# A change to a kernel

A Trainium2 kernel in raw Bass. Each change is traced through the code before it is run; then its result is given, and at the end why.

## The inputs

From the reference program:

~~~python
kernel_name = 'mk_recurrent_d2_jaxref_r8_bc4d9f'
~~~

The reference program's inputs, by name, type and shape:

~~~text
L0_attn_x: float32 [16, 256, 128]
L0_attn_gamma: float32 [128]
L0_attn_w_q: float32 [128, 1024]
L0_attn_w_kv: float32 [128, 2048]
L0_attn_null_kv: float32 [16, 4, 64]
L0_attn_q_scale: float32 [64]
L0_attn_k_scale: float32 [64]
L0_attn_w_out: float32 [1024, 128]
L0_ffn_gate_W: float32 [128, 8]
L0_ffn_gate_b: float32 [8]
L0_ffn_W1: float32 [8, 128, 512]
L0_ffn_b1: float32 [8, 512]
L0_ffn_W2: float32 [8, 512, 128]
L0_ffn_b2: float32 [8, 128]
L1_attn_Wq: float32 [128, 128]
L1_attn_Wk: float32 [128, 128]
L1_attn_Wv: float32 [128, 128]
L1_attn_Wfc: float32 [128, 128]
L1_attn_bfc: float32 [128]
L1_attn_gamma: float32 [128]
L1_attn_beta: float32 [128]
L1_ffn_Wg: float32 [128, 8]
L1_ffn_W1: float32 [8, 128, 512]
L1_ffn_b1: float32 [8, 512]
L1_ffn_W2: float32 [8, 512, 128]
L1_ffn_b2: float32 [8, 128]
~~~

## The kernel

This version passes the check below. Parts that the changes do not touch are left out, as marked.

~~~python
import concourse.bass as bass
from concourse import mybir
from contextlib import ExitStack
F32, I32 = mybir.dt.float32, mybir.dt.int32
ACT, ALU, AX = mybir.ActivationFunctionType, mybir.AluOpType, mybir.AxisListType
NB, N, D = 16, 256, 128
P = 128
T = NB * N
NT = T // P
H, DH = 16, 64
HC = H // 2
NNULL = 2
E, DFF = 8, 512
FC = DFF // P
BLK = 128
DBL = 2 * BLK
CAP = 2 * 2 * T // E
UNITS_OF = ((T + E * (BLK - 1)) // BLK, (2 * T + E * (BLK - 1)) // BLK)
NSMALL = E + 1
NBIG = tuple((u - NSMALL) // 2 for u in UNITS_OF)
NBLK0, NBLK1 = (n + NSMALL for n in NBIG)
SMALL = tuple(tuple(range(n, n + NSMALL)) for n in NBIG)
SMALL_OF_FOUR = ((), ())
PERIOD = ((4, 11), (4, 27))
NOWN = (3, NSMALL)
PLACES = (tuple(j % 4 if j < 15 else (4, 5, 6, 3, 0, 1, 2, 4, 5)[j - 15] for j in range(NBIG[0] + NSMALL)),
          tuple(j % 4 if j < NBIG[1] else 4 + j - NBIG[1] for j in range(NBIG[1] + NSMALL)))
NPLACES = 4 + 1
AGAIN = (22, None)
assert all((u - NSMALL) % 2 == 0 for u in UNITS_OF) and (NBLK0, NBLK1) == (24, 40)
NOROWS0 = UNITS_OF[0] * BLK
SPAN, CENTRE = 2 * T + DBL, T
NOROWS = E * SPAN
NBUF = 4
# ... lines 35 to 40 left out
ROW = D + 1
FB = 5
NFILL = 12
FILL = 2 * ROW
YROWS = 64 * ROW
C_ID, C_TRI, C_NB, C_M1, C_W8, C_RS, C_THR, C_JJ = 0, 128, 256, 320, 576, 584, 840, 841
C_END = C_JJ + (NBLK1 + 1)
NPAIR = H // 2
# ... lines 49 to 58 left out
def ring_uses(g, part, more):
    return [u for u in RING_USES[g][part] if u[2] <= more]
def step_uses(b, g, part):
    more = min(2, NB - 1 - b) if isinstance(b, int) else 2
    extra = None
    if isinstance(b, int) and b >= FB + 2:
        extra = {(1, 1): ("xt", "wt"), (3, 1): ("lg", "fold")}.get((g, part))
    return ring_uses(g, part, more) + ([(extra[b == FB + 2], max(b - FB - 3, 0), 0)] if extra else [])
# ... lines 67 to 78 left out
def block_kernel(nc, a):
    xe = (nc.dram_tensor("expert_rows0", (NOROWS0 + DBL, ROW), F32).ap(), nc.dram_tensor("expert_rows1", (NOROWS + DBL, ROW), F32).ap())
    yt = (nc.dram_tensor("expert_out0", (T, D), F32).ap(), nc.dram_tensor("expert_out1", (YROWS, D), F32).ap())
    rdd = nc.dram_tensor("recip_rows", (H, N), F32).ap()
# ... lines 83 to 85 left out
    with ctx:
# ... lines 87 to 90 left out
        bank = [ctx.enter_context(nc.psum_tensor(f"bank{i}", [P, 512], F32)) for i in range(8)]
        RING, SBANK, TBANK, MISC, OB = bank[0:2], bank[2:4], bank[4:6], bank[6], bank[7]
        const = sb("const", [P, C_END])
        ident, tri = const[:, C_ID:C_ID + P], const[:, C_TRI:C_TRI + P]
# ... lines 95 to 99 left out
        XN = sb("XN", [P, NT, ROW])
        RA = sb("RA", [P, NT * D])
# ... lines 102 to 119 left out
        def take(n, rows=P):
            at[0] += n
            assert at[0] <= ARENA, at[0]
            return arena[0:rows, at[0] - n:at[0]]
# ... lines 124 to 126 left out
        qT = take(2 * HC * N).rearrange("p (i c n) -> p i c n", i=2, c=HC)
        kT = take(2 * HC * N).rearrange("p (i c n) -> p i c n", i=2, c=HC)
        alibi = take(H * N).rearrange("p (h n) -> p h n", h=H)
        wqkv = take(3 * H * DH)
        Vt = take(2 * 2 * H * DH).rearrange("p (i t n) -> p i t n", i=2, t=2)
        OT0 = take(NPAIR * N).rearrange("p (c n) -> p c n", c=NPAIR)
        OT1 = take(NPAIR * N).rearrange("p (c n) -> p c n", c=NPAIR)
        OT = (OT0, OT1)
# ... lines 135 to 139 left out
        rB = take(NPAIR * N).rearrange("p (c n) -> p c n", c=NPAIR)
        xa = take(2 * N).rearrange("p (i n) -> p i n", i=2)
        ss = take(64).rearrange("p (t n) -> p t n", t=2)
        rn = take(64).rearrange("p (t n) -> p t n", t=2)
        nw1, nw2, c15, mhalf = take(64), take(64), take(64), take(8)
        xh = take(64).rearrange("p (t n) -> p t n", t=2)
        nkT = take(2 * H)
        snr = take(64)
        nsn = take(128).rearrange("p (i n) -> p i n", i=2)
        nmn = take(64).rearrange("p (i n) -> p i n", i=2)
        nm = take(64).rearrange("p (i n) -> p i n", i=2)
        den = take(64).rearrange("p (i n) -> p i n", i=2)
        ntmp = take(64)
        pn = take(64)
        dsum = take(32)
        comb = take(96).rearrange("p (t n) -> p t n", t=2)
        cT = take(N, 48)
        attn_end = at[0]
        wqT = OT0[:, :, :].rearrange("p c n -> p (c n)")[:, 0:HC * P].rearrange("p (c n) -> p c n", c=HC)
        XN2 = [buf.rearrange("p (t n) -> p t n", n=D)[:, i] for buf in
               (Vt[:, 1].rearrange("p t n -> p (t n)"), OT1[:, :, :].rearrange("p c n -> p (c n)")) for i in range(NT // 2)]
        pre = rB[:, :, :].rearrange("p c n -> p (c n)")[:, 0:10 * NT].rearrange("p (i j n) -> p i j n", i=5, j=2)
        nkp = rB[:, :, :].rearrange("p c n -> p (c n)")[0:2 * H, 512:640]
        VE2, RSTD2, T3, T4, NMR2 = (pre[:, i] for i in range(5))
        at[0] = 0
        z1 = take(2 * N).rearrange("p (i n) -> p i n", i=2)
        v1 = take(4 * 4 * D).rearrange("p (i t n) -> p i t n", i=4, t=2)
        s1b = take(2 * 384).rearrange("p (i n) -> p i n", i=2)
        p1b = take(2 * 384).rearrange("p (i n) -> p i n", i=2)
        pt1 = take(2 * 384).rearrange("p (i n) -> p i n", i=2)
        assert at[0] <= 4096 + 1024
        at[0] = 4096 + 1024
        wq1, wk1, wv1, wfc = (take(D) for _ in range(4))
        wvfc, wz, wrow = arena[:, at[0] - 2 * D:at[0]], wq1, wk1
        LG = take(NT * E)
        wturn = arena[:, at[0]:at[0] + 5 * D].rearrange("p (i n) -> p i n", i=5)
        M12, EQ2, LG2, MX, KM2, VAL, RUN = (take(n) for n in (2 * NT * E, 2 * 8 * E, 8 * E, NT, 8, 2 * NT, 2 * E))
        M12 = M12.rearrange("p (t k e) -> p t k e", k=2, e=E)
        VAL = VAL.rearrange("p (t k) -> p t k", k=2)
        assert at[0] <= 4096 + 1024 + 1600
        at[0] = 4096 + 1024 + 1600
        nm1, den1, rd1 = take(4), take(8), take(8)
        EQ, R1, R2 = (take(256) for _ in range(3))
        LIMS = take(512)
        KM, PZ = take(32), take(32)
        LIM, KEPT = take(2 * NT), take(2 * NT).rearrange("p (t k) -> p t k", k=2)
        CEN, OFF, SECOND, N1, LIM2, N2, HELD, BASE, UNI = (take(E) for _ in range(9))
        LIM16 = take(2 * E)
        FX, UX, CGX, HALF = take(E + 1), take(E + 1), take(E + 1), take(2 * E)
        FIRST, STEPS = take(2 * (E + 1)), take(2 * (E + 1))
        CMP, RSJ = take(NBLK1 * (E + 1)), take(NBLK1)
        rowtab1, padtab = take(NBLK1).bitcast(I32)[0:1, :], take(E).bitcast(I32)[0:1, :]
        XNC = take(4 * ROW).rearrange("p (t d) -> p t d", d=ROW)
        O1, FC1, FFN1_AT = 10784, 24128, 14880
        assert at[0] <= O1 and O1 + NT * D <= FFN1_AT and 2 * FC1 - O1 <= ARENA
        OF = arena[:, O1:2 * FC1 - O1].rearrange("p (k n) -> p k n", k=2)[:, :, 0:NT * D].rearrange("p k (t d) -> p k t d", d=D)
        GA = arena[:, 0:2 * NT * D].rearrange("p (k t n) -> p k t n", k=2, t=NT)
        BYPE, BYDVE = (0, 1, 3, 4, 6, 7), (2, 5)
# ... lines 198 to 205 stand in the diff
                    xb.rearrange("p (i t n) -> p i t n", i=NBUF, t=2), hT.rearrange("p (i n) -> p i n", i=2),
                    xbT.rearrange("p (i n) -> p i n", i=2), yb.rearrange("p (i n) -> p i n", i=NBUF),
                    idx.bitcast(I32).rearrange("p (i n) -> p i n", i=NBUF))
        SIZES = (NBUF * WCOLS, NBUF * D, NBUF * 2 * ROW, 2 * FC * DBL, 2 * DBL, NBUF * 2 * D, NBUF * 2)
        XNf = XN[:, :, :].rearrange("p t d -> p (t d)")
        RSf = RS_[:, :, :].rearrange("p t d -> p (t d)")
        FFN0 = ffn_buffers(XNf[:, 0:SIZES[0]], spare[:, 0:SIZES[1]], spare[:, SIZES[1]:SIZES[1] + SIZES[2]],
                           RSf[:, 1536:1536 + SIZES[3]], RSf[:, 1536 + SIZES[3]:1536 + SIZES[3] + SIZES[4]],
                           RA[:, 0:SIZES[5]], RA[:, SIZES[5]:SIZES[5] + SIZES[6]])
        at[0] = FFN1_AT
        FFN1 = ffn_buffers(*[take(n) for n in SIZES])
        assert at[0] <= FC1
        FFNB = (FFN0, FFN1)
        t0 = [0]
        def part(n):
            t0[0] += n
            assert t0[0] <= SIZES[1] + SIZES[2]
            return spare[:, t0[0] - n:t0[0]]
        TAB0 = [part(n) for n in (E + 1, E + 1, E + 1, 2 * E, E, 2 * (E + 1), 2 * (E + 1), max(E * T // BLK, NBLK0 * (E + 1)), NBLK0)]
        rowtab0 = spare[0:1, SIZES[1] + SIZES[2]:SIZES[1] + SIZES[2] + NBLK0].bitcast(I32)
        rowtab = (rowtab0, rowtab1)
        TAB = (TAB0, [FX, UX, CGX, HALF, UNI, FIRST, STEPS, CMP, RSJ])
        OWN = (RA[:, SIZES[5] + SIZES[6] + 4 * D:SIZES[5] + SIZES[6] + 4 * D + NOWN[0] * ROW].rearrange("p (k d) -> p k d", d=ROW), YROWS1)
        th = RA[:, SIZES[5] + SIZES[6]:SIZES[5] + SIZES[6] + 4 * D].rearrange("p (i n) -> p i n", i=2)
        LG0 = OT1[:, :, :].rearrange("p c n -> p (c n)")
        S = {n: sem(n) for n in (
            "const_in", "x_in0", "x_in1", "x_in2", "gate_in", "gate1_in", "gamma_in", "wq_in", "wkv_in", "wq_scaled", "wkv_scaled", "nkp_in", "alibi_in", "lg_read", "nv_full", "nv_evac", "scales_in", "w_in", "zero_done", "xe_zero", "ones_ready", "c15_ready", "dve_step",
            "stats_ready", "xn_ready", "xn2_ready", "tok_T", "tok_evac", "tok2_T", "tok2_evac", "logits_full", "lg_evac", "mask_ready",
            "rank_full", "rank_evac", "scale_ready", "nk_ready", "nk_full", "nk_evac", "wqT_full", "wqT_evac", "wn_full", "wn_evac", "owner_ready", "slots_ready", "scattered",
            "xa_in0", "xa_in1", "ring_full", "ring_evac", "sq_done", "ss_done", "seed_done", "newton", "qn_done", "seed_step", "pn_scaled",
            "sn_full", "s_full", "scores_seen", "ttr_done", "sn_step", "exp_done", "nsub_done", "pn_done", "den_step", "pt_full",
            "pt_evac", "comb_ready", "comb_seen", "sp_seen", "comb_full", "comb_evac", "recip_out", "recip_in", "o_full", "o_evac", "o_scaled",
            "y_full", "y_evac", "yT_evac", "y_turned",
            *[f"rows_in{q}" for q in range(NBUF)], *[f"w_in{q}" for q in range(NBUF)], "xT_full", "xT_evac", "h_full", "gelu_done",
            "ye_full", "ye_evac", "send_seen", *[f"sent{q}" for q in range(NPLACES)], "ids_ready", "filled", "x1_in0", "x1_in1", "tanh_done", "y_ready", "gated", "rows_known", "root_step",
            *[f"y1_in{q}" for q in range(8)], "second_scaled", "first", "tables_ready", "turned1", "mixed", "silu_done", "mixed_in", "l1w_in", "l1w_ready", "z1_full", "z1_evac", "v1_full", "v1_evac", "s1_full", "ttr1_done", "exp1_done", "pt1_full",
            "pt1_evac", "o1_full", "rd1_done", "rd_layer1", "o1_done", "attn1_done", "copied", "pads_ready", "first3", "copy_ids", "recip_half0", "recip_half1", "gate_exp", "single_rows", "norm_kept", "diag_ready", "mixed_sums", "out_ready", "out_done", "wexp")}
        class Chain:
            def __init__(self, eng, s):
                self.eng, self.s, self.n = eng, s, 0
            def __call__(self, ins):
                ins.then_inc(self.s, 1)
                self.n += 1
                self.eng.wait_ge(self.s, self.n)
        def null_at(b):
            return 4 if isinstance(b, int) and (b == 0 or b in RANK_STEP) else 3
        def ring_use(b, use):
            if isinstance(b, int):
                return RING_FIRST.index(use) if b == -1 else RING_AT[b, use]
            return b * RING_STEP + RING_START + step_order(b).index(use)
        def ring_bank(b, use):
            return ring_use(b if isinstance(b, int) else 0, use) % 2
        def pairs(eng, first, last, body):
            n = (last - first + 1) // 2
            if n > 0:
                with eng.Fori(0, n) as i:
                    body(i * 2 + first, first % 2)
                    body(i * 2 + (first + 1), (first + 1) % 2)
            if (last - first + 1) % 2:
                body(last, last % 2)
# ... lines 266 to 320 left out
        def normalise_tiles(act, src, dst, i0, n, stats, done):
            act.wait_ge(S["stats_ready"], stats)
            for i in range(i0, i0 + n):
                act.activation(dst[:, i], src[:, i], ACT.Identity, bias=NMR[:, i:i + 1], scale=RSTD[:, i:i + 1])\
# ... lines 325 to 344 left out
        def counts(v, link, part):
# ... lines 346 to 350 left out
        def blocks(v, link, layer, held, nthr, parts=(0, 1)):
            FX, UX, CGX, HALF, UNI, _, _, CMP, _ = TAB[layer]
            cm = CMP[:, 0:E * nthr].rearrange("p (e k) -> p e k", e=E)
            half = HALF.rearrange("p (e k) -> p e k", k=2)
            if 0 in parts:
                v.memset(FX[:, 0:1], 0.0)
                v.memset(UX[:, 0:1], 0.0)
                link(v.scalar_tensor_tensor(out=cm, in0=held.unsqueeze(2).to_broadcast([P, E, nthr]), scalar=1.0 / BLK,
                                            in1=cc(C_JJ, nthr).unsqueeze(1).to_broadcast([P, E, nthr]), op0=ALU.mult, op1=ALU.is_gt))
                link(v.tensor_reduce(half, cm.rearrange("p e (k two) -> p e two k", two=2), AX.X, ALU.add))
            if 1 in parts:
                v.tensor_tensor_scan(FX[:, 1:E + 1], ones[:, 0:E], half[:, :, 1], 0.0, ALU.mult, ALU.add)
                link(v.tensor_tensor(UNI, half[:, :, 0], half[:, :, 1], ALU.add))
                v.tensor_scalar(FX[:, 1:E + 1], FX[:, 1:E + 1], float(NBIG[layer]), None, ALU.min)
                link(v.tensor_tensor_scan(UX[:, 1:E + 1], ones[:, 0:E], UNI, 0.0, ALU.mult, ALU.add))
                link(v.scalar_tensor_tensor(out=CGX, in0=FX, scalar=-2.0, in1=UX, op0=ALU.mult, op1=ALU.add))
        def of_blocks(layer):
            n, nb = NBLK0 if layer == 0 else NBLK1, NBIG[layer]
            cj = TAB[layer][7][0:1, 0:n * (E + 1)].rearrange("p (j e) -> p j e", e=E + 1)
            return nb, n, cj
        def owners(v, link, layer):
            FX, _, CGX, _, _, _, _, _, RSJ = TAB[layer]
# ... lines 373 to 381 left out
        def tables(v, link, layer, parts=(0, 1, 2)):
            FX, UX, CGX, _, _, FIRST, STEPS, _, RSJ = TAB[layer]
            nb, n, cj = of_blocks(layer)
            first, steps = (x.rearrange("p (k e) -> p k e", k=2) for x in (FIRST, STEPS))
            if 0 in parts:
                v.memset(first[:, :, 0:1], 0.0)
                v.memset(steps[:, :, E:E + 1], BIG)
                if layer:
                    v.scalar_tensor_tensor(out=first[:, 0, 1:E + 1], in0=FX[:, 0:E], scalar=-float(DBL), in1=BASE, op0=ALU.mult, op1=ALU.add)
                    link(v.scalar_tensor_tensor(out=first[:, 1, 1:E + 1], in0=FX[:, 1:E + 1], scalar=float(DBL), in1=BASE, op0=ALU.mult, op1=ALU.add))
                    link(v.scalar_tensor_tensor(out=first[:, 1, 1:E + 1], in0=UX[:, 0:E], scalar=-float(BLK), in1=first[:, 1, 1:E + 1], op0=ALU.mult, op1=ALU.add))
                else:
                    v.tensor_scalar(first[:, 0, 1:E + 1], CGX[:, 0:E], float(BLK), None, ALU.mult)
# ... lines 395 to 401 left out
            if 2 in parts:
                for lo, hi, size in ((0, nb, DBL), (nb, n, BLK)):
# ... lines 404 to 406 left out
                v.tensor_scalar(rowtab[layer][:, 0:n], RSJ[0:1, 0:n], float((NOROWS0, NOROWS)[layer]), None, ALU.min)\
                 .then_inc(S["tables_ready"], 1)
        def rows(v, link, part):
# ... lines 410 to 414 left out
            if part == 2:
                link(v.tensor_scalar(CNT0[:, 24:32], TAB[0][1][:, 0:E], float(BLK), None, ALU.mult))
# ... lines 417 to 502 left out
            if part == 2:
                link(v.tensor_tensor(te(EQ), te(R1), M12[:, :, 1], ALU.mult))
                link(v.tensor_reduce(G2W, te(EQ), AX.X, ALU.add))
                link(v.scalar_tensor_tensor(out=PZ, in0=G1W, scalar=1e-9, in1=G2W, op0=ALU.add, op1=ALU.add))
                link(v.reciprocal(KM, PZ))
                for k, W in enumerate((G1W, G2W)):
                    link(v.tensor_tensor(W, W, KM, ALU.mult))
                    link(v.tensor_tensor(W, W, KEPT[:, :, k], ALU.mult))
        def scatter_rows(pool, layer, k, tiles, done):
            for i in tiles:
                pool.indirect_dma_start(
                    xe[layer][:, :], bass.IndirectOffsetOnAxis(ap=slots[:, k, i:i + 1], axis=0), XN[:, i, :], None,
                    bounds_check=(NOROWS0, NOROWS)[layer] - 1, oob_is_err=False).then_inc(S[done], 16)
        def quads(eng, first, last, body):
            n = (last - first + 1) // NBUF
            if n > 0:
                with eng.Fori(0, n) as i:
                    for q in range(NBUF):
                        body(i * NBUF + (first + q), q, i + first // NBUF)
            for j in range(first + n * NBUF, last + 1):
                body(j, j % NBUF, j // NBUF)
        def single(layer, j, q):
            return j in SMALL[layer] if isinstance(j, int) else q in SMALL_OF_FOUR[layer]
        def entry(layer, j, q, i):
            if isinstance(j, int):
                k = sum(m < j for m in SMALL[layer])
                return NBIG[layer] + k if j in SMALL[layer] else j - k
            few = SMALL_OF_FOUR[layer]
            k = sum(m < q for m in few)
            if q in few:
                return i * len(few) + (NBIG[layer] - len(few) + k)
            return i * (NBUF - len(few)) + (len(few) + q - k)
        def place(layer, j, q):
            return PLACES[layer][j] if isinstance(j, int) else q
        def outputs(layer, j, q):
            k = place(layer, j, q)
            n = 1 if single(layer, j, q) else 2
            return OWN[layer][:, k - NBUF, 0:D] if k >= NBUF else FFNB[layer][5][:, k, 0:n * D]
        def numbers(layer, j, q):
            k = place(layer, j, q)
            n = 1 if single(layer, j, q) else 2
            return OWN[layer][:, k - NBUF, D:D + 1].bitcast(I32) if k >= NBUF else FFNB[layer][6][:, k, 0:n]
        def sent_by(layer, k, last):
            return sum(16 if m in SMALL[layer] else 32 for m in range(last) if min(PLACES[layer][m], NBUF) == k)
        def sender(layer, j, q):
            return f"sent{min(place(layer, j, q), NBUF)}"
        def sends(layer, j, q, i):
            k = place(layer, j, q)
            before = layer * sent_by(0, k, NBLK0)
            if isinstance(j, int):
                return before + sent_by(layer, k, j)
            return i * 32 + before
        def ffn_sync(sp, layer, nblk, base, scattered, first_rows=None):
            W, B2 = a[f"wp_{layer}"], a[f"b2_{layer}"]
            wb, b2b, xb = FFNB[layer][0:3]
            def load_rows(j, q, i):
                n = 1 if single(layer, j, q) else 2
                row = sp.value_load(rowtab[layer][0:1, bass.ds(entry(layer, j, q, i), 1)], min_val=0, max_val=(NOROWS0, NOROWS)[layer])
# ... lines 561 to 570 stand in the diff
                sp.dma_start(b2b[:, q], B2[bass.ds(e, 1)].to_broadcast([P, D])).then_inc(S[f"w_in{q}"], 16)
# ... lines 572 to 582 stand in the diff
                sp.wait_ge(S["pads_ready"], 1)
                for e in range(E):
                    row = sp.value_load(padtab[0:1, e:e + 1], min_val=0, max_val=NOROWS)
                    sp.dma_start(xe[1][bass.ds(row, BLK), :], fill[:, 0:ROW]).then_inc(S["filled"], 16)
                sp.wait_ge(S["ttr_done"], NB * 16)
                sp.wait_ge(S["owner_ready"], 2)
                for j in range(NBUF):
                    load_weights(j, j, 0)
                sp.wait_ge(S["tables_ready"], 2)
                sp.wait_ge(S["scattered"], scattered)
                sp.wait_ge(S["first"], 16 * (NT - 4))
                sp.wait_ge(S["first3"], 16 * 4)
                sp.wait_ge(S["filled"], 16 * (1 + NFILL + E))
            else:
                sp.wait_ge(S["owner_ready"], 1)
                sp.wait_ge(S["scattered"], scattered)
                for j in range(NBUF):
                    load_weights(j, j, 0)
                sp.wait_ge(S["tables_ready"], 1)
            for j in range(NBUF):
                load_rows(j, j, 0)
            if first_rows is not None:
                first_rows()
            for j in range(2):
                sp.wait_ge(S["xT_evac"], j + (base + 1))
                load_rows(j + NBUF, j, 1)
            last = (PERIOD[layer][1] - NBUF - 1) // NBUF * NBUF
            quads(sp, 0, last - 1, step)
            for j in range(last, nblk - NBUF):
                step(j, j % NBUF, j // NBUF, j + NBUF + 2 < nblk)
        def ffn_send(pool, layer, nblk, base):
            def send(j, q, i):
                pool.wait_ge(S["ye_evac" if layer else "y_ready"], j + (base + 1))
                pool.sem_inc(S["send_seen"], 1)
                for t in range(1 if single(layer, j, q) else 2):
                    pool.indirect_dma_start(
                        yt[layer][:, :], bass.IndirectOffsetOnAxis(ap=numbers(layer, j, q)[:, t:t + 1], axis=0),
                        outputs(layer, j, q)[:, t * D:(t + 1) * D], None,
                        bounds_check=(1 + layer) * T - 1, oob_is_err=False).then_inc(S[sender(layer, j, q)], 16)
            first, last = PERIOD[layer]
            for j in range(first):
                send(j, j % NBUF, j // NBUF)
            quads(pool, first, last, send)
            for j in range(last + 1, nblk):
                send(j, j % NBUF, j // NBUF)
        def all_sent(eng, layer):
            for k in range(NPLACES):
                eng.wait_ge(S[f"sent{k}"], layer * sent_by(0, k, NBLK0) + sent_by(layer, k, (NBLK0, NBLK1)[layer]))
# ... lines 631 to 644 stand in the diff
                pe.wait_ge(S["xT_evac"], j + (base + 1))
                pe.wait_ge(S[f"w_in{q}"], (i + (counts[q] + 1)) * 32)
                n = BLK if single(layer, j, q) else DBL
                for c in range(FC):
                    mm = pe.matmul(HB[2 * (q % 2) + c // 2][:, (c % 2) * DBL:(c % 2) * DBL + n],
                                   wb[:, q, c * P:(c + 1) * P], xbT[:, q % 2, 0:n], start=True, stop=True)
                mm.then_inc(S["h_full"], 1)
            def down(j, q):
                p = q % 2
                pe.wait_ge(S["gelu_done"], j + (base + 1))
                if base or not isinstance(j, int) or j >= 2:
                    pe.wait_ge(S["ye_evac"], j + (base - 1))
                for t in range(1 if single(layer, j, q) else 2):
                    for c in range(FC):
                        mm = pe.matmul(YB[p][:, t * D:(t + 1) * D], hT[:, p, c * DBL + t * P:c * DBL + (t + 1) * P],
                                       wb[:, q, DFF + c * D:DFF + (c + 1) * D], start=(c == 0), stop=(c == FC - 1))
                mm.then_inc(S["ye_full"], 1)
            def step(j, q, i, more=2):
                if more >= 2:
                    turn(j + 2, (q + 2) % NBUF, i + (q + 2) // NBUF)
                if more >= 1:
                    up(j + 1, (q + 1) % NBUF, i + (q + 1) // NBUF)
                down(j, q)
            turn(0, 0, 0)
            turn(1, 1, 0)
            if between is not None:
                between(0)
            up(0, 0, 0)
            if between is not None:
                between(1)
            for j in range(NBUF):
                step(j, j, 0)
            m = (PERIOD[layer][1] - 1) // NBUF * NBUF
            quads(pe, NBUF, m - 1, step)
            for j in range(m, nblk):
                step(j, j % NBUF, j // NBUF, more=min(2, nblk - 1 - j))
        def ffn_scalar(act, layer, nblk, base, counts):
            HB = HBANKS[layer]
            wb, hT = FFNB[layer][0], FFNB[layer][3]
            def gelu(j, q, i):
                p = q % 2
                act.wait_ge(S["h_full"], j + (base + 1))
                act.wait_ge(S[f"w_in{q}"], (i + (counts[q] + 1)) * 32)
                n = BLK if single(layer, j, q) else DBL
                for c in range(FC):
                    ins = act.activation(hT[:, p, c * DBL:c * DBL + n], HB[2 * p + c // 2][:, (c % 2) * DBL:(c % 2) * DBL + n],
                                         ACT.Gelu, bias=wb[:, q, 2 * DFF + c:2 * DFF + c + 1])
                ins.then_inc(S["gelu_done"], 1)
            def half_tanh(j, q, first=False):
                act.wait_ge(S["ye_evac"], j + 1)
                if not first:
                    act.wait_ge(S["y_ready"], j - 1)
                n = D if single(layer, j, q) else 2 * D
                act.activation(th[:, q % 2, 0:n], outputs(layer, j, q), ACT.Tanh, scale=0.5).then_inc(S["tanh_done"], 1)
            def both(j, q, i):
                gelu(j, q, i)
                half_tanh(j - 1, (q + NBUF - 1) % NBUF)
            if layer:
                for j in range(NBUF):
                    gelu(j, j, 0)
                quads(act, NBUF, PERIOD[1][1], gelu)
                for j in range(PERIOD[1][1] + 1, nblk):
                    gelu(j, j % NBUF, j // NBUF)
            else:
                gelu(0, 0, 0)
                for j in range(1, 2 * NBUF):
                    gelu(j, j % NBUF, j // NBUF)
                    half_tanh(j - 1, (j - 1) % NBUF, j < 3)
                quads(act, 2 * NBUF, PERIOD[0][1], both)
                for j in range(PERIOD[0][1] + 1, nblk):
                    both(j, j % NBUF, j // NBUF)
                half_tanh(nblk - 1, (nblk - 1) % NBUF)
        def ffn_vector(v, layer, nblk, base, counts, flat=2 * NBUF, behind=None, between=None):
            XT, YB = bank[0:2], bank[6:8]
            _, b2b, xb, _, xbT, _, _ = FFNB[layer]
            def evac_x(j, q, i):
                v.wait_ge(S["xT_full"], j + (base + 1))
                if place(layer, j, q) < NBUF and (layer or not isinstance(j, int) or j >= NBUF):
                    v.wait_ge(S[sender(layer, j, q)], sends(layer, j, q, i))
# ... lines 724 to 730 stand in the diff
                v.wait_ge(S["ye_full"], j + (base + 1))
                v.wait_ge(S[f"w_in{q}"], (i + (counts[q] + 1)) * 32)
                if single(layer, j, q):
                    ins = v.tensor_tensor(outputs(layer, j, q), YB[q % 2][:, 0:D], b2b[:, q], ALU.add)
                else:
                    ins = v.tensor_tensor(outputs(layer, j, q).rearrange("p (t d) -> p t d", t=2),
                                          YB[q % 2][:, 0:2 * D].rearrange("p (t d) -> p t d", t=2),
                                          b2b[:, q].unsqueeze(1).to_broadcast([P, 2, D]), ALU.add)
                ins.then_inc(S["ye_evac"], 1)
            def silu2(j, q):
                v.wait_ge(S["tanh_done"], j + 1)
                n = D if single(layer, j, q) else 2 * D
                v.scalar_tensor_tensor(out=outputs(layer, j, q), in0=th[:, q % 2, 0:n], scalar=1.0, in1=outputs(layer, j, q), op0=ALU.add,
                                       op1=ALU.mult).then_inc(S["y_ready"], 1)
            def step(j, q, i, more=True):
                if not layer and not (isinstance(j, int) and j == 0):
                    silu2(j - 1, (q + NBUF - 1) % NBUF)
                if more:
                    evac_x(j + 2, (q + 2) % NBUF, i + (q + 2) // NBUF)
                add_b2(j, q, i)
            evac_x(0, 0, 0)
            evac_x(1, 1, 0)
            if between is not None:
                between()
            for j in range(flat):
                step(j, j % NBUF, j // NBUF)
                if behind is not None:
                    behind(j)
            m = max(flat, (PERIOD[layer][1] - 1) // NBUF * NBUF)
            quads(v, flat, m - 1, step)
            for j in range(m, nblk):
                step(j, j % NBUF, j // NBUF, more=j + 2 < nblk)
            if not layer:
                silu2(nblk - 1, (nblk - 1) % NBUF)
        loads0 = (0,) * NBUF
        loads1 = tuple((NBLK0 + NBUF - 1 - q) // NBUF for q in range(NBUF))
        room = [t0[0]]
        def behind_tables(n):
            room[0] += n
            assert room[0] <= SIZES[1] + SIZES[2]
            return spare[:, room[0] - n:room[0]]
        M1_0, RANK0, INC0, ROWS0, CNT0, PZ0, KM0 = (behind_tables(n) for n in (256, 256, 256, 256, 64, NT, NT))
        LOG0, EQ0, TOT0, MX0 = LG0[:, 0:256], LG0[:, 256:512], LG0[:, 512:768], LG0[:, 768:768 + NT]
        xr = RA[:, :].rearrange("p (t d) -> p t d", d=D)
        XPART = (0, 4, 16, NT)
        SETS = [(0, 1), (2, 3), (4, 5), (6, 7)] + [(b,) for b in range(8, NB - 2)] + [(NB - 2, NB - 1)]
        first_tile = lambda m: 2 * SETS[m][0]
        set_tiles = lambda m: slice(2 * SETS[m][0], 2 * SETS[m][-1] + 2)
        GROUPS = [(0, 1), (2, 3), (4, 5), (6, 7), (8, 9), (10,)]
        RANK_STEP = {FB + 5: 0, FB + 7: 1, FB + 9: 2}
        RB = lambda b: bass.ds(b * N, N)
        MIXB = bank[2:6] + bank[0:2] + bank[6:8]
        block = ctx.enter_context(nc.Block())
        @block.sync
        def _(sp):
            def load_x(h):
                s = slice(*XPART[h:h + 2])
# ... lines 788 to 805 left out
            sp.dma_start(xe[0].rearrange("r d -> (r d)").rearrange("(p r d) -> p r d", p=64, d=FILL),
                         fill[0:64, :].unsqueeze(1).to_broadcast([64, (NOROWS0 + DBL) // 128, FILL])).then_inc(S["xe_zero"], 16)
            sp.dma_start(xe[1][NOROWS:NOROWS + DBL, :].rearrange("(p r) d -> p (r d)", p=P), fill[:, :]).then_inc(S["filled"], 16)
            def fill_part(i):
                flat, n = yt[1].rearrange("r d -> (r d)").rearrange("(r d) -> r d", d=FILL), 336
                last = flat.shape[0] if i == NFILL - 1 else (i + 1) * n
                k = (last - i * n) // 16
# ... lines 813 to 820 left out
            def spread(b):
# ... lines 822 to 826 left out
                for k in range(2):
                    sp.dma_start(rB[64 * k:64 * k + 64], rdd.rearrange("(c k) n -> k c n", k=2)[k:k + 1].to_broadcast([64, NPAIR, N]))\
# ... lines 829 to 872 left out
            for i in range(2):
                half = slice(i * NPAIR // 2, (i + 1) * NPAIR // 2)
                for k in range(2):
                    sp.dma_start(rB[64 * k:64 * k + 64, half],
                                 rdd.rearrange("(c k) n -> k c n", k=2)[k:k + 1, half].to_broadcast([64, NPAIR // 2, N]))\
# ... lines 878 to 892 left out
        def _(pool):
            pool.memset(fill[:, :], 0.0).then_inc(S["zero_done"], 1)
            pool.wait_ge(S["zero_done"], 1)
            pool.memset(fill[:, :].rearrange("p (r d) -> p r d", d=ROW)[:, :, D].bitcast(I32), 1 << 20).then_inc(S["zero_done"], 1)
# ... lines 897 to 932 left out
            def scale_out(b, p):
                last = isinstance(b, int) and b == NB - 1
                if not last:
                    pool.wait_ge(S["recip_in"], (b + 1) * 32)
                for i in range(4):
                    if last and i % 2 == 0:
# ... lines 939 to 1020 left out
            def last_rows():
# ... lines 1022 to 1024 left out
                for i in range(n):
                    pool.indirect_dma_start(
                        xe[1][:, :], bass.IndirectOffsetOnAxis(ap=slots[:, 1, t0 + i:t0 + i + 1], axis=0), XNC[:, i, :], None,
                        bounds_check=NOROWS - 1, oob_is_err=False).then_inc(S["scattered"], 16)
# ... lines 1029 to 1044 left out
        def _(pe):
            def tokens(g):
# ... lines 1047 to 1049 left out
                for i in range(4):
                    mm = pe.transpose(TBANK[g % 2][:, P * i:P * i + P], XN2[4 * g + i], ident)
# ... lines 1052 to 1063 left out
            def ranks1(g, out):
# ... lines 1065 to 1069 left out
                pe.matmul(totals[:, 0], ident, RUN, start=True, stop=True)
# ... lines 1071 to 1073 left out
            def turn1(m, out):
                t0, n = first_tile(m), 2 * len(SETS[m])
                pe.wait_ge(S["xn_ready"], NT + t0 + n)
                for i in range(n):
                    mm = pe.transpose(out[:, P * i:P * i + P], XN[:, t0 + i, 0:D], ident)
# ... lines 1079 to 1087 left out
            def ring_in(use, bnk, b, p):
                n = ring_use(b, use)
                if not isinstance(n, int) or n >= 2:
# ... lines 1091 to 1095 left out
                elif use[0] == "wt":
                    pe.wait_ge(S["l1w_ready"], 1)
                    for i, w in enumerate((wq1, wk1, wturn[:, 3])):
                        mm = pe.transpose(RING[bnk][:, P * i:P * i + P], w, ident)
# ... lines 1100 to 1108 left out
                else:
                    t, k = use[1] // 4, use[1] % 4
                    pe.wait_ge(S["qn_done"], b * NQ + (use[1] + 1 + NQ))
                    for c in range(4):
                        mm = pe.transpose(RING[bnk][:, P * c:P * c + P], raw[:, t, 512 * k + P * c:512 * k + P * c + P],
                                          ident)
# ... lines 1115 to 1127 left out
            def turn_p(b, c):
                for k in range(2):
                    pe.wait_ge(S["exp_done"], b * 16 + (2 * c + k + 1))
                    if not isinstance(b, int) or b or c:
                        pe.wait_ge(S["pt_evac"], b * 16 + (2 * c + k - 1))
                    for j in range(3):
                        mm = pe.transpose(TBANK[k][:, P * j:P * j + P],
                                          SPb[:, c % 2, 384 * k + P * j:384 * k + P * j + P], ident)
                    mm.then_inc(S["pt_full"], 1)
            def weigh(b, p, c):
                pe.wait_ge(S["pt_evac"], b * 16 + (2 * c + 2))
                if c % 2 == 0 and (not isinstance(b, int) or b or c):
                    pe.wait_ge(S["o_evac"], b * 4 + c // 2)
                for j in range(2):
                    for k in range(2):
                        h = 2 * c + k
                        mm = pe.matmul(OB[64 * k:64 * k + 64, N * (c % 2) + P * j:N * (c % 2) + N],
                                       Vt[:, p, j, DH * h:DH * h + DH],
                                       PTb[:, c % 2, 384 * k + N * j:384 * k + N + P * j], start=(j == 0), stop=(j == 1),
# ... lines 1147 to 1149 left out
            def turn_comb(b):
                pe.wait_ge(S["comb_ready"], b + 1)
                if not isinstance(b, int) or b:
                    pe.wait_ge(S["yT_evac"], b)
                pe.sem_inc(S["comb_seen"], 1)
                for t in range(2):
                    mm = pe.transpose(MISC[0:3 * H, t * P:(t + 1) * P], comb[:, t, :], ident)
                mm.then_inc(S["comb_full"], 1)
            def project(b, p, i):
                if i == 0:
                    pe.wait_ge(S["comb_evac"], b + 1)
                    pe.matmul(MISC[:, 0:N], nvw, cT[0:2 * H, :], start=True, stop=False)
                pe.wait_ge(S["o_scaled"], b * 4 + (i + 1))
                for c in (2 * i, 2 * i + 1):
                    mm = pe.matmul(MISC[:, 0:N], wo0[:, c], OT[p][:, c, :], start=False, stop=(c == HC - 1))
                if i == 3:
                    mm.then_inc(S["y_full"], 1)
            def turn_back(b, p):
                pe.wait_ge(S["yT_evac"], b + 1)
                pe.wait_ge(S["comb_evac"], b + 2)
                for t in range(2):
                    mm = pe.transpose(MISC[:, N + t * D:N + (t + 1) * D], OT[p][:, 0, t * P:(t + 1) * P], ident)
# ... lines 1172 to 1183 left out
            def step(b, p, i, more=2, before=True, flushed=False):
                g = RANK_STEP.get(b) if isinstance(b, int) else None
# ... lines 1186 to 1190 left out
                for c in range(NPAIR):
# ... lines 1192 to 1194 left out
                    elif more:
# ... lines 1196 to 1198 left out
                    if c:
                        if isinstance(b, int) and b == 0 and c == 1:
# ... lines 1201 to 1208 left out
                    if c == 1 and before and not (isinstance(b, int) and b < 2):
                        turn_back(b - 2, p)
                    if isinstance(b, int) and b == 0 and c == 3:
                        ranks(M1_0, MISC[:, 0:256], MISC[:, 256:512])
                    if c == null_at(b) and more:
                        if before:
                            pe.wait_ge(S["comb_evac"], b)
                            if not (isinstance(b, int) and b < 2):
# ... lines 1217 to 1219 left out
                        if isinstance(b, int) and b == 0:
# ... lines 1221 to 1223 left out
                    if c >= first:
                        if c == first and more:
# ... lines 1226 to 1237 left out
            def nulls():
# ... lines 1239 to 1244 left out
                for c in range(HC):
                    mm = pe.transpose(SBANK[c // 4][:, P * (c % 4):P * (c % 4) + P], wqkv[:, P * c:P * c + P], ident)
                mm.then_inc(S["wqT_full"], 1)
            def null_keys():
                pe.wait_ge(S["nk_ready"], 1)
                pe.wait_ge(S["nv_evac"], 1)
                pe.transpose(MISC[:, 0:2 * H], nkp, ident[0:2 * H, 0:2 * H]).then_inc(S["nk_full"], 1)
# ... lines 1252 to 1298 left out
            for b in range(FB + 1, NB):
                step(b, b % 2, b // 2, more=min(2, NB - 1 - b), flushed=b == FB + 1)
            finish(NB - 1, 1)
            ZB, VB, OB1, SC, RT, PT = bank[0], bank[1], bank[2], bank[3:5], bank[5], bank[7]
            def zv1(b):
                if b >= 12:
                    pe.wait_ge(S["tok_evac"], min(b - 12, 2) + 1)
                x = RSf[:, b * N:(b + 1) * N]
                if b:
                    pe.wait_ge(S["z1_evac"], b)
                pe.matmul(ZB[:, 0:N], wz, x, start=True, stop=True).then_inc(S["z1_full"], 1)
                if b:
                    pe.wait_ge(S["v1_evac"], b)
                for t in range(2):
                    mm = pe.matmul(VB[:, t * N:(t + 1) * N], x[:, t * P:(t + 1) * P], wvfc, start=True, stop=True)
                mm.then_inc(S["v1_full"], 1)
            def scores1(b):
                p = b % 2
                x = RSf[:, b * N:(b + 1) * N]
# ... lines 1318 to 1321 left out
                pe.matmul(SC[p][:, P:P + N], z1[:, p, P:N], x, start=True, stop=True).then_inc(S["s1_full"], 1)
            def weigh1(b):
# ... lines 1324 to 1327 left out
                for t, k, j in ((0, 0, 0), (1, 1, 0), (1, 2, 1)):
                    mm = pe.matmul(OB1[:, t * N:(t + 1) * N], pt1[:, b % 2, P * k:P * k + P], v1[:, b % 4, j, :],
                                   start=(j == 0), stop=(j == t))
                mm.then_inc(S["o1_full"], 1)
            def step1(b):
# ... lines 1333 to 1336 left out
                for k in range(3):
                    mm = pe.transpose(PT[:, P * k:P * k + P], p1b[:, p, P * k:P * k + P], ident)
# ... lines 1339 to 1408 left out
        def _(act):
# ... lines 1410 to 1414 left out
            def tokens_out(g):
                act.wait_ge(S["tok2_T"], g + 1)
                dst = RA[:, 512 * g:512 * g + 512] if g else xa[:, :, :].rearrange("p i n -> p (i n)")
                act.activation(dst, TBANK[g % 2][:, :], ACT.Copy).then_inc(S["tok2_evac"], 1)
# ... lines 1419 to 1425 left out
            def ring_out(use, n_use, bnk, p):
# ... lines 1427 to 1429 left out
                if kind == "unit":
                    t, k = UNITS[n]
                    dst = raw[:, t, 512 * k:512 * k + 512] if k < 4 else Vt[:, p, t, 512 * (k - 4):512 * (k - 3)]
                    ins = act.activation(dst, src[:, :], ACT.Copy)
# ... lines 1434 to 1466 left out
            def step(b, p, more=2, before=True, x1=None, first=()):
# ... lines 1468 to 1470 left out
                for c in range(NPAIR):
# ... lines 1472 to 1477 left out
                    elif more:
# ... lines 1479 to 1482 left out
                    elif more:
# ... lines 1484 to 1512 left out
            for b in range(FB + 1, NB):
                step(b, b % 2, more=min(2, NB - 1 - b), before=b > FB + 1, x1=b - FB - 1)
# ... lines 1515 to 1521 left out
            def evac_zv1(b):
# ... lines 1523 to 1526 left out
                act.activation(z1[:, p], bank[0][:, 0:N], ACT.Copy).then_inc(S["z1_evac"], 1)
# ... lines 1528 to 1536 left out
            def exp1(b):
# ... lines 1538 to 1543 left out
                act.activation(p1b[:, p, P:P + N], s1b[:, p, P:P + N], ACT.Exp, bias=nm1[:, 2 * p + 1:2 * p + 2], scale=-1.0,
# ... lines 1545 to 1602 left out
        def _(v):
# ... lines 1604 to 1686 left out
            def rows_max(b, p, c):
                v.wait_ge(S["s_full"], b * NPAIR + (c + 1))
                v.sem_inc(S["scores_seen"], 1)
                for k in range(2):
                    h = 2 * c + k
                    for t in range(2):
                        n = P * (t + 1)
                        ins = v.tensor_tensor_reduce(out=SPb[:, c % 2, 384 * k + P * t:384 * k + P * t + n],
                                                     in0=SBANK[k][:, P * t:P * t + n], in1=alibi[:, h, N - n:N], scale=-1.0,
# ... lines 1696 to 1720 left out
            def comb_out(b):
                v.wait_ge(S["comb_full"], b + 1)
                v.tensor_copy(cT, MISC[0:3 * H, 0:N]).then_inc(S["comb_evac"], 1)
# ... lines 1724 to 1729 left out
            def yT_out(b, p):
                v.wait_ge(S["y_full"], b + 1)
                v.tensor_scalar(OT[p][:, 0, :], MISC[:, 0:N], 0.5, None, ALU.mult).then_inc(S["yT_evac"], 1)
            def y_back(b):
                v.wait_ge(S["y_turned"], b + 1)
                v.tensor_copy(RS_[:, bass.ds(b * 2, 2), :].rearrange("p t d -> p (t d)"), MISC[:, N:2 * N]).then_inc(S["y_evac"], 1)
# ... lines 1736 to 1747 left out
            def step(b, p, more=2, routing=False, before=True, flushed=False, x1=None):
                for c in range(NPAIR):
# ... lines 1750 to 1757 left out
                    elif more:
                        rows_max(b + 1, 1 - p, 0)
                    if c == 3 and isinstance(b, int) and b in RANK_STEP:
# ... lines 1761 to 1763 left out
                    if more == 2:
# ... lines 1765 to 1771 left out
                    if routing and c in (5, 6):
                        counts(v, link, c - 5)
                    if routing and c == 7:
                        rows(v, link, 0)
                    if b == 1:
                        if c == 0:
                            rows(v, link, 1)
                            v.wait_ge(S["ones_ready"], 1)
                        if c in (1, 2):
                            blocks(v, link, 0, CNT0[:, 0:8], T // BLK, (c - 1,))
                        if c in (3, 4):
                            rows(v, link, c - 1)
                    if c == 0 and before and not flushed:
                        comb_out(b - 1)
                    if c == 1 and before and not (isinstance(b, int) and b < 2):
                        y_back(b - 2)
                    if c == null_at(b) and more:
                        null_scores(b + 1, 1 - p)
                    if c == 6 and more == 2:
                        seeds(b + 2)
                    if isinstance(b, int) and c == 2 and b in (FB + 3, FB + 8):
# ... lines 1793 to 1797 left out
                    if isinstance(b, int) and b == FB + 1 and c == 5:
# ... lines 1799 to 1835 left out
            for b in range(FB + 1, NB):
                step(b, b % 2, more=min(2, NB - 1 - b), flushed=b == FB + 1, x1=b - FB - 1)
# ... lines 1838 to 1841 left out
            def rows_max1(b):
# ... lines 1843 to 1848 left out
                v.tensor_tensor_reduce(out=s1b[:, p, P:P + N], in0=SC[p][:, P:P + N], in1=mask1[:, :], scale=-SCL,
                                       scalar=-NEG, op0=ALU.add, op1=ALU.min, accum_out=nm1[:, 2 * p + 1:2 * p + 2])\
                 .then_inc(S["ttr1_done"], 1)
            def residual(b):
# ... lines 1853 to 1857 left out
                for t in range(2):
                    ins = v.scalar_tensor_tensor(out=OF[:, :, 2 * b + t], in0=OB1[:, t * N:(t + 1) * N].rearrange("p (k d) -> p k d", k=2),
# ... lines 1860 to 1867 left out
            def behind(j):
# ... lines 1869 to 1887 left out
                if j > NB + NT // 4 + 3:
                    n = j - NB - NT // 4 - 4
                    sl = slice(4 * BYPE[n], 4 * BYPE[n] + 4)
                    for k, W in enumerate((G1W, G2W)):
                        ins = v.tensor_tensor(DG[:, n, :, k], ident.unsqueeze(1).to_broadcast([P, 4, D]),
# ... lines 1893 to 1939 left out
            blocks(v, link, 1, HELD, CAP // BLK)
# ... lines 1941 to 1978 left out
def constants(np):
# ... lines 1980 to 1993 left out
    c[:, C_THR:C_THR + NTHR] = BLK * np.arange(NTHR)
    c[:, C_JJ:C_JJ + NBLK1 + 1] = np.arange(NBLK1 + 1)
    alibi = np.zeros((P, H, N), np.float32)
    dist = (p[:, None] - p[None, :]).astype(np.float32)
    for h in range(H):
        alibi[:, h, 0:P] = -(dist + P) * slopes[h]
        alibi[:, h, P:N] = np.where(dist < 0, np.float32(NEG), -dist * slopes[h])
# ... lines 2001 to 2004 left out
def kernel(**inputs):
# ... lines 2006 to 2029 left out
    a["out"] = nc.dram_tensor("out_0", (NB, N, D), _mybir.dt.float32, kind="ExternalOutput").ap()
# ... lines 2031 to 2033 left out
~~~

## The check

Each version is built for the chip and then run in the instruction-level simulator with its race detector on. The run must end, and the outputs must be finite and agree with the reference within bounds. A version can fail by a data race, a semaphore race, a deadlock, NaN or inf, wrong values, a read of memory that it has not written, or a refusal by the build. The simulator fills memory that was never written with NaN and refuses most reads of bytes that still belong to an earlier tile.

## Change 1, to the kernel above

~~~diff
--- before.py
+++ after.py
@@ -198,8 +198,9 @@
         at[0] = FC1 + NT * D
         DG = take(len(BYPE) * 4 * 2 * D).rearrange("p (q t k n) -> p q t k n", t=4, k=2, n=D)
         warm = take(1)
-        SROWS = take(NSMALL * ROW).rearrange("p (k d) -> p k d", k=NSMALL)
+        SROWS1 = take(NSMALL * ROW).rearrange("p (k d) -> p k d", k=NSMALL)
         YROWS1 = take(NOWN[1] * ROW).rearrange("p (k d) -> p k d", d=ROW)
+        SROWS = (OT0[:, :, :].rearrange("p c n -> p (c n)")[:, N:N + NSMALL * ROW].rearrange("p (k d) -> p k d", k=NSMALL), SROWS1)
         LAST = (0, 1, 3, 2, 4, 6, 5, 7)
         def ffn_buffers(wb, b2b, xb, hT, xbT, yb, idx):
             return (wb.rearrange("p (i n) -> p i n", i=NBUF), b2b.rearrange("p (i n) -> p i n", i=NBUF),
@@ -561,10 +562,11 @@
                 src = xe[layer][bass.ds(row, n * BLK), :].rearrange("(t p) d -> p t d", p=P)
                 sp.dma_start(xb[:, q, 0:n], src).then_inc(S[f"rows_in{q}"], 16)
             def load_single(k):
-                at_ = k + NBIG[1]
-                row = sp.value_load(rowtab[1][0:1, bass.ds(at_, 1)], min_val=0, max_val=NOROWS)
-                dst = SROWS[:, k] if isinstance(k, int) else SROWS[:, bass.ds(k, 1)].rearrange("p k d -> p (k d)")
-                sp.dma_start(dst, xe[1][bass.ds(row, BLK), :]).then_inc(S["single_rows"], 16)
+                at_ = k + NBIG[layer]
+                row = sp.value_load(rowtab[layer][0:1, bass.ds(at_, 1)], min_val=0, max_val=(NOROWS0, NOROWS)[layer])
+                to = SROWS[layer]
+                dst = to[:, k] if isinstance(k, int) else to[:, bass.ds(k, 1)].rearrange("p k d -> p (k d)")
+                sp.dma_start(dst, xe[layer][bass.ds(row, BLK), :]).then_inc(S["single_rows"], 16)
             def load_weights(j, q, i):
                 e = sp.value_load(owner[0:1, bass.ds(entry(layer, j, q, i), 1)], min_val=0, max_val=E - 1)
                 sp.dma_start(wb[:, q], W[bass.ds(e, 1)].rearrange("e p n -> p (e n)")).then_inc(S[f"w_in{q}"], 16)
@@ -572,11 +574,11 @@
             def step(j, q, i, more=True):
                 sp.wait_ge(S["ye_evac"], j + (base + 1))
                 load_weights(j + NBUF, q, i + 1)
-                if layer and q == 1 and not isinstance(j, int):
+                if q == 1 and not isinstance(j, int):
                     load_single(i)
-                if layer and isinstance(j, int) and last <= j < last + NSMALL - last // NBUF:
+                if isinstance(j, int) and last <= j < last + NSMALL - last // NBUF:
                     load_single(j - last + last // NBUF)
-                if more and not (layer and single(1, j + NBUF + 2 if isinstance(j, int) else j, q)):
+                if more and not single(layer, j + NBUF + 2 if isinstance(j, int) else j, q):
                     sp.wait_ge(S["xT_evac"], j + (base + 3))
                     load_rows(j + NBUF + 2, (q + 2) % NBUF, i + (q + 2 + NBUF) // NBUF)
             if layer:
@@ -631,14 +633,15 @@
         HBANKS = (bank[2:6], bank[4:6] + bank[2:4])
         def ffn_tensor(pe, layer, nblk, base, counts, between=None):
             XT, HB, YB = bank[0:2], HBANKS[layer], bank[6:8]
+            rows = [layer * ((NBIG[0] + NBUF - 1 - q) // NBUF) for q in range(NBUF)]
             wb, _, xb, hT, xbT, _, _ = FFNB[layer]
             def turn(j, q, i):
-                if layer and single(1, j, q):
-                    pe.wait_ge(S["single_rows"], NSMALL * 16)
-                    mm = pe.transpose(XT[q % 2][:, 0:P], SROWS[:, j - NBIG[1], 0:D], ident)
+                if single(layer, j, q):
+                    pe.wait_ge(S["single_rows"], (layer + 1) * NSMALL * 16)
+                    mm = pe.transpose(XT[q % 2][:, 0:P], SROWS[layer][:, j - NBIG[layer], 0:D], ident)
                 else:
-                    pe.wait_ge(S[f"rows_in{q}"], (i + (counts[q] + 1)) * 16)
-                    for t in range(1 if single(layer, j, q) else 2):
+                    pe.wait_ge(S[f"rows_in{q}"], (i + (rows[q] + 1)) * 16)
+                    for t in range(2):
                         mm = pe.transpose(XT[q % 2][:, t * P:(t + 1) * P], xb[:, q, t, 0:D], ident)
                 mm.then_inc(S["xT_full"], 1)
             def up(j, q, i):
@@ -724,7 +727,7 @@
                 if j == AGAIN[layer]:
                     v.wait_ge(S[f"sent{NBUF}"], sent_by(layer, NBUF, j))
                 n = 1 if single(layer, j, q) else 2
-                ids = SROWS[:, j - NBIG[1]:j - NBIG[1] + 1, D] if layer and n == 1 else xb[:, q, 0:n, D]
+                ids = SROWS[layer][:, j - NBIG[layer]:j - NBIG[layer] + 1, D] if n == 1 else xb[:, q, 0:n, D]
                 v.tensor_copy(numbers(layer, j, q), ids.bitcast(I32))
                 v.tensor_copy(xbT[:, q % 2, 0:n * BLK], XT[q % 2][:, 0:n * BLK]).then_inc(S["xT_evac"], 1)
             def add_b2(j, q, i):
~~~

### Trace

1. Hunks in order.
 - Buffers: `SROWS` becomes a pair. Entry 1 is the old arena area; entry 0 is a view of `OT0`, columns N to N + 9*129.
 - `load_single`: takes `NBIG[layer]`, `rowtab[layer]`, `xe[layer]`, `SROWS[layer]`; still increments `single_rows`.
 - `step` of `ffn_sync`: both layers now call `load_single`, and both skip `load_rows` for single blocks.
 - `ffn_tensor`: new list `rows`; `turn` reads `SROWS[layer]` and waits `(layer + 1) * NSMALL * 16`; the `rows_in` target changes.
 - `evac_x`: `ids` comes from `SROWS[layer]` when n == 1.

2. Constants. `UNITS_OF[0]` = (4096 + 8*127)//128 = 39, so `NBIG[0]` = 15 and `SMALL[0]` = 15..23. `UNITS_OF[1]` = 9208//128 = 71, so `NBIG[1]` = 31 and `SMALL[1]` = 31..39. These agree with the asserted 24 and 40 blocks.

3. Does the view fit and have the right shape? `OT0` has NPAIR*N = 8*256 = 2048 columns, and 256 + 1161 = 1417. It fits. The flattening is the same form as the one for `wqT`. No new arena space is taken, so `YROWS1` keeps its offset.

4. Which other names cover those bytes? The takes before qT fill 0..6720; then `take` gives qT 6720..10816, kT ..14912, alibi ..19008, wqkv ..22080, Vt ..26176, OT0 26176..28224. `SROWS[0]` is therefore 26432..27593. FFN1 starts at 14880; with 1028 weight columns its sizes 4112 + 512 + 1032 + 2048 + 512 + 1024 + 8 = 9248 end exactly at FC1 = 24128. So its `xb` is 19504..20536 and `hT` starts at 20536; neither overlaps `SROWS[0]`. `OF` has 10784..14880 and 24128..28224; the second range holds `SROWS[0]`, but `OF` is written only in layer 1. FFN0 uses XN, spare, RS_ and RA; of these only spare is in the arena, below qT. `LG0` is in OT1; `XN2` is in Vt and OT1.

5. Is `OT0` alive during the layer 0 FFN? The loops `for b in range(FB + 1, NB)` with `flushed=b == FB + 1` place that FFN after batch 5 and before batch 6. Batch 4 used `OT[0]`, batch 5 `OT[1]`. The last whole-width reads of `OT0` are `project(4, 0, i)` with `OT[p][:, c, :]`. After that only `OT[p][:, 0, :]` is used, by `yT_out` and `turn_back`, and this is columns 0..256. The view starts at N = 256, so even a late `turn_back(4)` does not meet it. The flush code itself is left out.

6. Could SP write the view before `project(4)` has read it? The first write is in the first quad at q = 1, j = 1, after `sp.wait_ge(S["ye_evac"], j + (base + 1))`, value 2 with base 0. That increment follows `ye_full` of block 1, which the PE issues after batch 4's projection. The Trainium skill states that matmuls start and complete in program order. The read is finished.

7. How many layer 0 singles are loaded? `last` = (11 - 4 - 1)//4*4 = 4. `quads(sp, 0, 3, step)` runs one trip; j is a loop value there, so q == 1 gives `load_single(0)`. The plain loop covers j = 4..19. The condition is 4 <= j < 4 + 9 - 1 = 12, so j = 4..11 give k = 4 - 4 + 1 = 1 up to 8. Total 9, each slot once. In layer 1, `last` = 20: five from quads (0..4), then j = 20..23 give 5..8. Also 9. `last` is bound before the first call of `step` in either layer.

8. Are all big rows still loaded in layer 0? The start loads 0..3 and then 4, 5. In the quad `single(0, j, q)` tests `q in ()`, false, so j = 0..3 load 6..9. For plain j, j + 6 >= 15 skips; j = 4..8 load 10..14. All of 0..14 are loaded once.
 The totals by q are q0 {0,4,8,12} 4, q1 {1,5,9,13} 4, q2 {2,6,10,14} 4, q3 {3,7,11} 3. The new formula (15 + 3 - q)//4 gives 4, 4, 4, 3. So layer 1's first wait on q = 3 is (0 + 3 + 1)*16 = 64, which is its fourth load there. Layer 0 multiplies by 0 and waits 16 for i = 0.

9. Weights keep `counts`: layer 0 still loads weights for all 24 blocks, and `loads1` gives 6 per q. `up`, `gelu` and `add_b2` wait with `counts[q]`, unchanged. `turn` no longer mixes the two counts.

10. Does the `single_rows` wait deadlock? `turn(15)` is issued by the PE in step j = 13, before `down(13)`. It waits 1*9*16 = 144. The ninth load is in SP's step j = 11, which needs `ye_evac` >= 12, met by block 11. Block 12's `down` is already issued, so nothing depends on `turn(15)`. SP's steps j <= 8 that load rows wait `xT_evac` >= j + 3, at most 11, from turns far earlier. No cycle.

11. Can `single_rows` be met by mixed increments? The Trainium skill warns that early engine completions of later DMAs can fill a partial count. Here 144 is the total of all layer 0 loads, so no subset meets it. Layer 1's loads come after `sp.wait_ge(S["ttr_done"], NB * 16)`, hence after batch 15's scores, which the PE issues after the layer 0 turns. The layer 1 wait is 288, again the full total of 18 loads.

12. Are the sources ready? Layer 0 waits `scattered` before its loads and `tables_ready` >= 1 before `load_rows`; the row index at_ = 15..23 lies inside the 24 entries of `rowtab0`. Rows are capped at `NOROWS0`, and `xe[0]` has NOROWS0 + 256 rows, so 128 rows from the cap remain inside. The DMA moves [128, 129] into all 128 partitions, so the transpose of `[:, k, 0:D]` and column D read only written bytes. The dynamic `to[:, bass.ds(k, 1)]` view has one row of 129, like the old one.

13. `ids` as `SROWS[0][:, k:k + 1, D]` is [P, 1], bitcast to I32, matching `numbers` with n = 1. Vector's read follows `xT_full`, and the PE's transpose followed the wait for 144. The order is transitive.

14. Who writes `OT0` next? Batch 6's output at `o_evac`, after `o_full` from the PE. The PE had earlier waited `xT_evac` 24 in `up(23)`, and that increment sits behind the `ids` copy on Vector's FIFO queue. So both readers of `SROWS[0]` are done. Layer 1's writes to `OF`, whose second half lies over `OT0`, come later still.

15. What did the dropped waits protect? For j >= 9 SP no longer waits `xT_evac` up to 20, but its last plain step waits `ye_evac` >= 20 at j = 19, and Vector runs `evac_x(21)` before `add_b2(19)`. Nothing is weakened. `rows` shadows the outer helper only inside `ffn_tensor`, whose printed body never calls that helper.

16. Weighing: no fault found. The riskiest access is the DMA into `OT0` in the middle of layer 0. It is closed in front by `ye_evac` behind `project(4)`, behind by `up`'s `xT_evac` wait, and beside it by the start at column N. The remaining risk is a use of `OT0` in the omitted flush, `between` or `behind` code. The forecast is a pass.

Verdict before the run: it passes the check (chance of passing: 84 in 100).

### Result

The version deadlocked.

~~~text
DeadlockException: Deadlock detected!
simulate(): machine quiescent with 9 timeline(s) still parked — deadlock:
  Core 0: PE waits for SP, SP waits for DVE, DVE waits for PE.
  The program has branches, so an instruction said to be still to come may never run.
  Core 0: PE is stuck at I-5688 (Matmult, kernel.py:641): single_rows (Sem249) is 128 and must be >= 144. SP I-1484 (DMACopy, kernel.py:569) would add 16, but comes 278 instructions after I-814, where SP is stuck; 4 more instructions would add to it.
  Core 0: SP is stuck at I-814 (TensorLoad, kernel.py:571): ye_evac (Sem195) is 13 and must be >= 14. DVE I-13019 (TensorTensor, kernel.py:739) would add 1, but comes 3 instructions after I-13015, where DVE is stuck; 50 more instructions would add to it.
  Core 0: DVE is stuck at I-13015 (TensorCopy, kernel.py:731): xT_full (Sem190) is 15 and must be >= 16. PE I-5688 (Matmult, kernel.py:641) would add 1, but PE is stuck at it; 32 more instructions would add to it.
  Core 0: ACT is stuck at I-10282 (EventSemaphore, just before kernel.py:693): h_full (Sem192) is 14 and must be >= 15. PE I-5694 (Matmult, kernel.py:652) would add 1, but comes 5 instructions after I-5688, where PE is stuck; 33 more instructions would add to it.
  Core 0: PL is stuck at I-2793 (EventSemaphore, just before kernel.py:620): y_ready (Sem207) is 13 and must be >= 14. DV
~~~

## Trying a fix

PE is stuck in `turn(15)`: `single_rows` is 128, eight loads of 16, and nine are required. SP, in `load_weights` after `ye_evac` >= 14, is already at j = 13. The five increments still to come match layer 1's one looped and four plain loads, so layer 0's own code is finished, one load short. Its plain steps j = 4..11 issue k = 1..8. Slot 0 rests on the changed line `if q == 1 and not isinstance(j, int):`, inside a `quads` call of exactly one trip. The missing load shows that j was an integer there, likely because `Fori(0, 1)` yields a constant; layer 1 has five trips and is unaffected. The message is cut in its Pool line. A repair must issue slot 0 whichever type j has. Lowering the 144 wait would leave block 15 reading unloaded rows.

~~~diff
--- before.py
+++ after.py
@@ -575,5 +575,5 @@
                 sp.wait_ge(S["ye_evac"], j + (base + 1))
                 load_weights(j + NBUF, q, i + 1)
-                if q == 1 and not isinstance(j, int):
+                if q == 1 and (not isinstance(j, int) or j < last):
                     load_single(i)
                 if isinstance(j, int) and last <= j < last + NSMALL - last // NBUF:
~~~

With an integer j = 1 below `last` = 4, slot 0 is loaded; j = 5 and 9 are excluded, so the total is nine and the count 144. Layer 1 still issues five plus four, ending at 288. The new risk is the earliest write into `OT0`, columns 256..384, after `ye_evac` >= 2, and anything in the later steps that the deadlock hid. The printed order covers both, so a pass is likely. Chance of passing: 86 in 100.

The patched version passed the check.

The pass confirms that j was an integer in the one-trip loop: the old and new conditions differ only for an integer j below `last`, with `q == 1`. The patch cures the fault and gives up nothing of the change, since it adds a missing load and no wait. What `Fori` does inside stays inferred from the runs, and the patched version was not run on a chip. Two sentences of the try need correcting. At the deadlock the single-block loads of layer 0 were finished, but SP still had its steps j = 13 to 19 of that layer to run. The printed order also does not cover the early write into `OT0` by itself: the lines that place `project(4)` and the flush before the layer 0 FFN are left out, so there the evidence is the pass in the simulator with its race detector on.

## Why change 1 failed

The rule comes from the code and the message: a semaphore wait needs its full count, so each load it counts has to be issued whichever type the index has. Before the change only layer 1 used this path, with five trips and a loop value, and layer 0 loaded its single blocks through `load_rows`. A chip running the failing program would hang as well (not run).

The trace in hindsight. Step 7 failed: "`quads(sp, 0, 3, step)` runs one trip; j is a loop value there, so q == 1 gives `load_single(0)`". That a one-trip `Fori` yields a non-integer was assumed. `Fori` itself is not printed. The printed code did show that the whole load hung on `isinstance(j, int)`, and that layer 0 gives n = 1 where layer 1 gives 5, so the moved test met a new kind of index.

Step 10 inherited the error: it placed PE correctly at `turn(15)` in step 13, but the load in step j = 11 was the eighth, so the wait closes a cycle. Step 11's totals fall too: 8 loads in layer 0, and 17*16 = 272 of the 288 for both layers. Step 8's reason is wrong for an integer j: `single` tests j + 6 = 6..9 against 15..23. Its result, false, stands.

Step 6 names the wrong first write for the failing version: nothing goes into the view at j = 1, and the first load there is `load_single(1)` in the plain step j = 4, after `ye_evac` >= 5. Its conclusion stands, since that is later still; in the patched version the load at j = 1 is the first write, as the step describes. Step 12 counts on a DMA into every slot, but none writes slot 0 in the failing version, where `turn(15)` stops before it reads that slot. Steps 13 and 14 rest on a wait for 144 that is never met there. Step 16 found no fault and left the type of the index out of the remaining risks. The recounts in steps 3 and 9 hold.

To carry over. When a branch on `isinstance(j, int)` is extended to another loop, compute that loop's trip count first, and check the count of increments for both kinds of index if the loop has a single trip.
